# A change to a kernel

A Trainium2 kernel in raw Bass. Each change is traced through the code before it is run; then its result is given, and at the end why.

## The inputs

From the reference program:

~~~python
kernel_name = 'mk_gnn_resnorm_d2_gnn_r8_6b7390'
~~~

The reference program's inputs, by name, type and shape:

~~~text
x: float32 [1250, 512]
src: int32 [21250]
dst: int32 [21250]
edge_weight: float32 [21250]
node_vec1: float32 [1250, 1]
L0_gnn_f_w1: float32 [64, 16]
L0_gnn_f_b1: float32 [16]
L0_gnn_f_w2: float32 [16, 16]
L0_gnn_f_b2: float32 [16]
L0_gnn_s1_w: float32 [4, 16, 512]
L0_gnn_s1_b: float32 [4, 512]
L0_gnn_b1_w: float32 [4, 16, 512]
L0_gnn_b1_b: float32 [4, 512]
L0_gnn_wq: float32 [4, 512, 512]
L0_gnn_bq: float32 [4, 512]
L0_gnn_wk: float32 [4, 512, 512]
L0_gnn_bk: float32 [4, 512]
L0_gnn_wv: float32 [4, 512, 512]
L0_gnn_bv: float32 [4, 512]
L0_gnn_wo: float32 [4, 512, 512]
L0_gnn_bo: float32 [4, 512]
L0_gnn_s2_w: float32 [4, 16, 512]
L0_gnn_s2_b: float32 [4, 512]
L0_gnn_b2_w: float32 [4, 16, 512]
L0_gnn_b2_b: float32 [4, 512]
L0_gnn_m_w1: float32 [4, 512, 512]
L0_gnn_m_b1: float32 [4, 512]
L0_gnn_m_w2: float32 [4, 512, 512]
L0_gnn_m_b2: float32 [4, 512]
L1_gnn_weight: float32 [512, 512]
~~~

## The kernel

This version passes the check below. Parts that the changes do not touch are left out, as marked.

~~~python
from contextlib import ExitStack
import concourse.bass as bass
from concourse import mybir
ALU = mybir.AluOpType
ACT = mybir.ActivationFunctionType
AX = mybir.AxisListType
F32 = mybir.dt.float32
F32R = mybir.dt.float32r
BF16 = mybir.dt.bfloat16
F16 = mybir.dt.float16
I32 = mybir.dt.int32
P = 128
N = 1250
NT = -(-N // P)
NP = NT * P
LAST = N - (NT - 1) * P
D = 512
KT = D // P
H = 4
DH = D // H
LAYERS = 4
C16 = 16
# ... lines 23 to 27 left out
GK = 3
GE = GK * P
NG = -(-E // GE)
WIN = 28
SLOT = 128
CHUNK_G = 4
# ... lines 34 to 36 left out
UNROLL_G = 2 * CHUNK_G
# ... lines 38 to 42 left out
SLOTS = 6
STACK = SLOTS * C16 + 4
MB2_AT = 5
AHEAD_PIECES = KT + 2
S1, S2, B1, B2, BV, BO, MB2 = range(7)
KINDS, CKINDS = 7, 4
BIAS_ROWS = 3 * LAYERS * KT
BIG = 3.0e38
COND_PART = (0, 0, 0, 1, 1, 2)
WEIGHT_PART = (0, 1, 2, 0, 1, 0)
# ... lines 53 to 65 stand in the diff
TURN = (6.28125, 2029.0 / 2 ** 20, TWO_PI - 6.28125 - 2029.0 / 2 ** 20)
MAGIC = 1.5 * 2 ** 23
PI_IN = 3.1415925
# ... lines 69 to 79 left out
QKO = KT
MLP1 = QKO + 3 * H
MLP2 = MLP1 + KT
# ... lines 83 to 88 left out
PER = dict(
# ... lines 90 to 99 left out
    piece_hi=4 * H + 2 * KT, piece_split=4 * H + 2 * KT, pads_zero=3,
    bias_cur=1,
)
def build(nc, T, out):
    ctx = ExitStack()
    with ctx:
        def sb(name, shape, dt, c=ctx):
            return c.enter_context(nc.sbuf_tensor(name, shape, dt))
        def sem(name):
            return ctx.enter_context(nc.semaphore(name))
        w_dram = nc.dram_tensor("w_table", [NT, P, N], F32).ap()
        l_dram = nc.dram_tensor("l_table", [NT, P, N], F32).ap()
        w_stack = nc.dram_tensor("w_stack", [SLOTS, C16, CKINDS, LAYERS, D], BF16).ap()
        b_stack = nc.dram_tensor("b_stack", [3, KINDS, LAYERS, D], BF16).ap()
        ident = sb("ident", [P, P], F32)
        cstack = sb("cstack", [STACK, NP], BF16)
        stacks = sb("stacks_sb", [STACK, KINDS - 1, D], BF16)
# ... lines 117 to 124 left out
        drop = sb("drop", [P, 1], F32)
        nmax = sb("nmax", [P, 4], F32)
# ... lines 127 to 152 stand in the diff
            x0 = sb("x0", [P, NT, D], F32, fin)
        with ExitStack() as tables:
            CW = sb("CW", [P, 2, NT, N], F32, tables)
# ... lines 156 to 176 left out
        with ExitStack() as prep:
            rest_of_weights = sb("rest_of_weights", [P, V_HEAD], F32, prep)
            with ExitStack() as load:
                iota_i = sb("iota_i", [P, NP], I32, load)
# ... lines 181 to 197 left out
        with ExitStack() as fin:
            z_hi = sb("z_hi", [P, NT, D], F32R, fin)
            z_lo = sb("z_lo", [P, NT, D], F32R, fin)
        v_hi = sb("v_hi", [P, NT, D], F32R)
# ... lines 202 to 207 stand in the diff
                wpart = sb("wpart", [P, 3, NG, GK], BF16, prep)
        with ExitStack() as prep:
            row_part += [sb(f"row_part{i}", [KINDS + CKINDS * C16, LAYERS * D], BF16, prep) for i in (1, 2)]
            bias_rows = sb("bias_rows", [BIAS_ROWS, P], F32, prep)
# ... lines 212 to 218 left out
        with ExitStack() as prep:
# ... lines 220 to 222 left out
            iota_h = sb("iota_h", [P, NP], F16, prep)
# ... lines 224 to 228 left out
        prob = sb("prob", [P, 3, NP], F32)
        ps = ctx.enter_context(nc.psum_tensor("ps", [P, 8 * 512], F32))
        def bank(b, lo=0, hi=512):
            return ps[:, b * 512 + lo:b * 512 + hi]
        S = {name: sem(name) for name in PER}
        piece_in = [sem(f"piece_in{i}") for i in range(2)]
# ... lines 235 to 246 stand in the diff
        a_dist, a_onehot = sem("a_dist"), sem("a_onehot")
        e_win, e_parts, e_onehot, e_sum, e_count, e_chain = (sem(n) for n in ("e_win", "e_parts", "e_onehot", "e_sum", "e_count", "e_chain"))
        g_chain, g_onehot, g_sum = (sem(n) for n in ("g_chain", "g_onehot", "g_sum"))
# ... lines 250 to 256 stand in the diff
        fvar, x0_bn = sem("fvar"), sem("x0_bn")
        pool_passed, dve_passed, act_passed = sem("pool_passed"), sem("dve_passed"), sem("act_passed")
        z_ready, z_hi_done, z_split, pad_zero = (sem(n) for n in ("z_ready", "z_hi_done", "z_split", "pad_zero"))
# ... lines 260 to 266 stand in the diff
            return 7 if name in LATE_VALUES else (4, 7)[JOBS.index(name) % 2]
        def qk_bank(h, c):
# ... lines 269 to 271 left out
        def nt(t):
            return slice(t * P, (t + 1) * P)
        def y_tile(t):
            return yT[:, t, 0], yT[:, t, 1]
        def y_cols(k, lo, hi):
            return yT[:, lo // P:hi // P, 0, k, :], yT[:, lo // P:hi // P, 1, k, :]
        NCHUNKS = ((0, 512), (512, 1024), (1024, NP))
        def round_view(PT, n, r):
            b = bank(5 + n % 2)
            if r == 2:
                return (PT[:, 8:10, :].rearrange("p d (j c) -> p j d c", j=2),
                        b.rearrange("p (j d c) -> p j d c", j=2, d=2))
            j, d = ROUNDS[r][0]
            return PT[:, d:d + 4, j * P:(j + 1) * P], b.rearrange("p (d c) -> p d c", d=4)
        def pieces(h, g, r):
# ... lines 287 to 290 left out
            if r == 3 and g == 0:
                return [QKO + 3 * h + 2]
# ... lines 293 to 298 stand in the diff
                return raw, wv_hi[:, n, :], wv_lo[:, n, :]
            if n >= MLP1:
                which, t = divmod(n - MLP1, KT)
                return raw, mw_hi[which][:, t, :], mw_lo[which][:, t, :]
            what = (n - QKO) % 3
            if what == 2:
                return raw, wo_hi[:], wo_lo[:]
            return raw.rearrange("p (t n) -> p t n", t=KT), wqk_hi[:, what], wqk_lo[:, what]
        def store(sp, j):
            n = P if j < NT - 1 else LAST
            sp.wait_ge(res_ready, j + 1)
            sp.dma_start(out[j * P:j * P + n, :], res[0:n, j % 2, :]).then_inc(stored[j % 2], 16)
# ... lines 311 to 318 stand in the diff
                sp.dma_start(dst[0:FULL_G, :], src[0:rows].rearrange("(g e) -> g e", e=GE)).then_inc(loaded, 16)
# ... lines 320 to 328 stand in the diff
            for k, name in enumerate(("s1_w", "s2_w", "b1_w", "b2_w")):
                rows = slice(KINDS + k * C16, KINDS + (k + 1) * C16)
                sp.dma_start(row_raw[rows, :].rearrange("j (l d) -> j l d", l=LAYERS),
                             T["L0_gnn_" + name].rearrange("l j d -> j l d")).then_inc(rows_in, 16)
# ... lines 333 to 340 stand in the diff
            sp.wait_ge(row_parts, 3)
            for i, part in enumerate(WEIGHT_PART):
                for k in range(CKINDS):
                    sp.dma_start(w_stack[i, :, k].rearrange("j l d -> j (l d)"),
                                 row_part[part][KINDS + k * C16:KINDS + (k + 1) * C16, :]).then_inc(stack_out, 16)
            for part in range(3):
                sp.dma_start(b_stack[part].rearrange("k l d -> k (l d)"), row_part[part][0:KINDS, :]).then_inc(stack_out, 16)
            def load_stacks(l, w, b, loaded):
                sp.dma_start(stacks[0:SLOTS * C16, w, :],
                             w_stack[:, :, w, bass.ds(l, 1), :].rearrange("i j k o d -> (i j) k (o d)")).then_inc(loaded, 16)
                sp.dma_start(stacks[SLOTS * C16:SLOTS * C16 + 3, b, :],
                             b_stack[:, b, bass.ds(l, 1), :].rearrange("i k o d -> i k (o d)")).then_inc(loaded, 16)
            def start_rows(l):
# ... lines 354 to 385 stand in the diff
            sp.wait_ge(tables_done, 1)
            for i in range(3):
# ... lines 388 to 400 stand in the diff
            def layer(l, ahead):
                sp.wait_ge(S["m2_ready"], START + l * NT)
                load_stacks(l, slice(S2, CKINDS, 2), slice(S2, CKINDS, 2), stacks2_in)
                sp.dma_start(stacks[SLOTS * C16:SLOTS * C16 + 3, MB2_AT:MB2_AT + 1, :],
                             b_stack[:, MB2:KINDS, bass.ds(l, 1), :].rearrange("i k o d -> i k (o d)")).then_inc(stacks2_in, 16)
# ... lines 406 to 438 left out
        def _(pool):
            pool.memset(src_i[:], -1).then_inc(pre_set, 1)
            pool.memset(nil[:], 0.0).then_inc(iota_set, 1)
            pool.memset(ident[:], 0.0).then_inc(iota_set, 1)
            pool.iota(iota_i[:], [[1, NP]], base=0, channel_multiplier=0).then_inc(iota_set, 1)
# ... lines 444 to 461 stand in the diff
            def link(m):
# ... lines 463 to 501 stand in the diff
                pool.tensor_copy(cparts[:, :, 3, :], c32[:, 1]).then_inc(cond_parts, 1)
                link(pool.tensor_copy(cparts[:, :, 4, :], c32[:, 1]))
                pool.wait_ge(cond_parts, 1)
                link(pool.tensor_tensor(c32[:, 1], c32[:, 1], cparts[:, :, 3, :], ALU.subtract))
                pool.tensor_copy(cparts[:, :, 5, :], c32[:, 1]).then_inc(cond_parts, 1)
# ... lines 507 to 516 stand in the diff
                with pool.If(flag < 1):
                    pool.wait_ge(e_win, c + 1)
# ... lines 519 to 528 left out
            def layer(l, ahead):
# ... lines 530 to 540 left out
                def rest(n, after=0):
                    wait("piece_hi", after * PER["piece_hi"] + n + 1)
                    raw, hi, lo = piece_parts(n)
                    pool.tensor_tensor(lo, raw, hi.bitcast(F32), ALU.subtract).then_inc(S["piece_split"], 1)
# ... lines 545 to 553 left out
                    wait("h_relu", 0)
                    settled()
# ... lines 556 to 561 stand in the diff
                settled()
                for b in range(3):
                    pool.memset(prob[:, b, N:NP], 0.0).then_inc(S["pads_zero"], 1)
# ... lines 565 to 598 left out
            for n in range(2 * NT):
                i = n % 4
                pool.wait_ge(fstats, n + 1)
                pool.tensor_scalar(rs[:, i:i + 1], mv[:, i, 1:2], EPS, None, ALU.add).then_inc(fvar, 1)
                pool.wait_ge(fvar, n + 1)
                pool.tensor_tensor(rs[:, i:i + 1], rs[:, i:i + 1], half[:], ALU.pow).then_inc(frstd, 1)
# ... lines 605 to 612 stand in the diff
            def biases():
                act.wait_ge(bias_turned, 1)
                act.activation(bias_all[:].rearrange("p k l t -> p (k l t)"), bank(7, 0, BIAS_ROWS), ACT.Copy)\
                   .then_inc(bias_copied, 1)
            def row_hi(i):
                if i == 0:
                    act.wait_ge(rows_in, 16 * (KINDS + CKINDS))
                else:
                    act.wait_ge(rchain, i)
# ... lines 622 to 629 stand in the diff
            def silu(i):
                lo, hi = NCHUNKS[i]
                act.wait_ge(hraw, i + 1)
                act.activation(hcond[:, lo:hi], ps[0:C16, (6 + i % 2) * 512:(6 + i % 2) * 512 + hi - lo], ACT.Silu, bias=f_b1[:, 0:1])\
                   .then_inc(hsilu, 1)
            def cond_copy():
                act.wait_ge(cond_raw, 1)
                raw = bank(7, 0, NT * C16).rearrange("p (t c) -> p t c", c=C16)
                act.activation(c32[:, 0], raw, ACT.Copy).then_inc(cond_hi, 1)
                act.activation(cparts[:, :, 0:3, :], raw.unsqueeze(2).to_broadcast([P, NT, 3, C16]), ACT.Copy).then_inc(cond_hi, 1)
            def cond_stack():
                act.wait_ge(cond_turned, 1)
# ... lines 642 to 651 stand in the diff
                for work in between.get(n, ()):
                    work()
                if n % UNROLL_G == DVE_GROUP:
# ... lines 655 to 670 left out
            def log_counts(n):
                t = L_ORDER[n]
                act.activation(CW[:, 0, t, :], CW[:, 0, t, :], ACT.Ln, bias=tiny[:]).then_inc(mask_ln, 1)
                act.wait_ge(mask_ln, 2 * n + 1)
                if n >= 2:
                    act.wait_ge(mask_done, n - 1)
                act.activation(lneg[:, n % 2, :], CW[:, 0, t, :], ACT.Relu, bias=drop[:], scale=ABSENT / 40).then_inc(mask_ln, 1)
            def layer(l, ahead):
                def wait(name, n):
                    act.wait_ge(S[name], START + l * PER[name] + n)
                def y_hi_(n, after=0):
                    t = n % NT
                    wait("y_turned", after * PER["y_turned"] + n + 1)
                    if l == 0 and n < NT and not after:
                        weights_stored(t)
                    act.activation(y_tile(t)[0], bank(5 + n % 2).rearrange("p (k c) -> p k c", k=KT),
                                   ACT.Copy).then_inc(S["y_hi"], 1)
# ... lines 688 to 694 stand in the diff
                        at += hi - lo
                    m.then_inc(S["qk_hi"], 1)
# ... lines 697 to 736 left out
                def piece_hi(n, after=0):
# ... lines 738 to 746 left out
                    raw, hi, _ = piece_parts(n)
# ... lines 748 to 753 left out
                wait("m2_ready", 0)
                wait("bias_cur", 1)
# ... lines 756 to 761 stand in the diff
                        for n in ACT_L_AT.get(t, ()):
                            log_counts(n)
# ... lines 764 to 831 left out
            for j in range(NT):
                for r, (lo, hi) in enumerate(WT_ROUNDS):
# ... lines 834 to 837 left out
                    act.activation(WT_hi[:, j % 2, lo:hi, :], bank(5 + n % 2, 0, (hi - lo) * P).rearrange("p (k c) -> p k c", c=P),
                                   ACT.Copy).then_inc(wt_hi_done, 1)
        @block.vector
# ... lines 841 to 857 stand in the diff
            dve.tensor_copy(ef[:, 2, :], dst_i[:]).then_inc(dst_cast, 1)
            dve.wait_ge(dst_cast, 1)
            link(dve.tensor_reduce(gcol[:, 0:1], ef[:, 2, :], AX.X, ALU.min))
            link(dve.tensor_scalar(gcol[:, 0:1], gcol[:, 0:1], float(N - WIN), None, ALU.min))
            dve.tensor_scalar(ef[:, 1, :], ef[:, 2, :], gcol[:, 0:1], None, ALU.subtract).then_inc(off_made, 1)
            dve.wait_ge(off_made, 1)
            dve.tensor_reduce(gcol[:, 1:2], ef[:, 1, :], AX.X, ALU.max).then_inc(off_made, 1)
            cols = GK * NG
# ... lines 866 to 880 left out
            link(dve.tensor_copy(parts[2], wres[:]))
            turned(2, 3).then_inc(eplan, 1)
            link(dve.tensor_reduce(viol[:], grow[:, 1, :], AX.X, ALU.max))
# ... lines 884 to 889 stand in the diff
                                  iota_h[:, 0:WIN].unsqueeze(1).unsqueeze(1).to_broadcast([P, CHUNK_G, GK, WIN]),
# ... lines 891 to 896 left out
            flag = dve.value_load(grow_i[0:1, NG:NG + 1], min_val=0, max_val=1)
            with dve.If(flag < 1):
                window(0, slice(0, CHUNK_G))
                for j in range(AHEAD):
                    for b in range(GK if j == DVE_GROUP else GK - 1):
# ... lines 902 to 909 stand in the diff
                dve.bn_aggr(mv[:, t, :], bn[:, t % 2, :]).then_inc(S["stats_ready"], 1)
            def groups(i):
                for j in range(UNROLL_G):
                    dve.wait_ge(e_sum, START + i * UNROLL_G + j + 1)
                    base = dve.value_load(grow_i[0:1, bass.ds(i * UNROLL_G + j, 1)], min_val=0, max_val=N - WIN)
                    sums = ps[:, (j % 2) * 3 * 512:(j % 2) * 3 * 512 + NT * SLOT].rearrange("p (t s) -> p t s", s=SLOT)
                    sums = sums[:, :, 0:4 * WIN].rearrange("p t (k w) -> p k t w", k=4)
                    counts = CW[:, 0, :, bass.ds(base, WIN)]
                    weights = CW[:, 1, :, bass.ds(base, WIN)]
                    at = START + i * 3 * UNROLL_G + 3 * j
                    ahead = bass.ds(i * UNROLL_G + j + AHEAD, 1)
                    dve.wait_ge(e_chain, at)
                    dve.tensor_tensor(weights, weights, sums[:, 1], ALU.add).then_inc(e_chain, 1)
                    dve.wait_ge(e_count, START + i * UNROLL_G + j)
                    dve.tensor_tensor(counts, counts, sums[:, 0], ALU.add).then_inc(e_count, 1)
                    dve.wait_ge(e_chain, at + 1)
                    dve.tensor_tensor(weights, weights, sums[:, 2], ALU.add).then_inc(e_chain, 1)
                    sources(j + AHEAD, 0, ahead)
                    dve.wait_ge(e_chain, at + 2)
                    dve.tensor_tensor(weights, weights, sums[:, 3], ALU.add).then_inc(e_chain, 1)
                    sources(j + AHEAD, 1, ahead)
                    if (j + AHEAD) % UNROLL_G == DVE_GROUP:
                        sources(j + AHEAD, 2, ahead)
                    if j == 0:
# ... lines 934 to 948 stand in the diff
                with dve.Fori(0, NT) as s:
                    with dve.Fori(0, NG) as g:
                        for b in range(GK):
                            step = s * NG * GK + g * GK + b
# ... lines 953 to 963 left out
                            for k in range(2):
                                dst = CW[:, k, bass.ds(s, 1), :].rearrange("p o n -> p (o n)")
# ... lines 966 to 968 left out
            def log_table(n):
                t = L_ORDER[n]
                dve.wait_ge(mask_ln, 2 * n + 2)
                dve.scalar_tensor_tensor(out=CW[:, 0, t, :], in0=CW[:, 0, t, :], scalar=1.0 / SCALE, in1=lneg[:, n % 2, :],
                                         op0=ALU.mult, op1=ALU.subtract).then_inc(mask_done, 1)
# ... lines 974 to 1002 left out
            def layer(l, ahead):
# ... lines 1004 to 1049 left out
                def pt_lo_(h, g, r):
# ... lines 1051 to 1053 left out
                    lo, _ = round_view(PT_lo, n, r)
# ... lines 1055 to 1077 left out
                for t in range(2, NT):
# ... lines 1079 to 1081 left out
                        center(t + 2)
                    y_lo_(t)
# ... lines 1084 to 1090 stand in the diff
                    elif t == 3:
                        stats(NT - 1)
# ... lines 1093 to 1176 left out
            def first(l, step):
# ... lines 1178 to 1181 left out
                else:
                    center(step)
                    y_lo_(step - 2)
                    norm(step)
# ... lines 1186 to 1193 stand in the diff
            def flink(m):
                fn[0] += 1
# ... lines 1196 to 1260 left out
        def _(pe):
            def mm(o, a, b, start, stop):
                return pe.matmul(o, a, b, start=start, stop=stop)
# ... lines 1264 to 1268 left out
            cols = GK * NG
            def turn_edges(kind, b):
                for k in range(GK):
                    at = b * 512 + k * NG
# ... lines 1273 to 1282 left out
            pe.wait_ge(off_made, 2)
            for i in range(2):
# ... lines 1285 to 1301 stand in the diff
                    o = bank(7, t * C16, (t + 1) * C16)
                    mm(o, hcond[:, nt(t)], f_w2[:], True, False)
                    m = mm(o, f_one[:], f_b2[:], False, True)
                m.then_inc(cond_raw, 1)
            def turn_cond():
                pe.wait_ge(cond_parts, 2)
                for t in range(NT):
# ... lines 1309 to 1315 stand in the diff
                for work in between.get(n, ()):
                    work()
                with pe.If(flag < 1):
# ... lines 1319 to 1326 left out
                    for s in range(NT):
                        for b in range(GK):
                            at = (n % 2) * 3 * 512 + s * SLOT
# ... lines 1330 to 1334 left out
            with pe.Else():
                with pe.Fori(0, NT) as s:
                    with pe.Fori(0, NG) as g:
                        for b in range(GK):
                            step = s * NG * GK + g * GK + b
# ... lines 1340 to 1415 left out
                def values(t):
                    wait("y_split", t + 1)
                    job_bank_free(f"v{t}")
                    if t == 0:
                        wait("piece_split", QKO)
                    o = bank(job_bank(f"v{t}"))
                    mm(o, cstack[:, nt(t)], stacks[:, BV, :], True, False)
                    for k in range(KT):
                        m = mm3(o, yT[:, t, 0, k, :], yT[:, t, 1, k, :], wv_hi[:, k, :], wv_lo[:, k, :], False, k == KT - 1)
                    m.then_inc(S["v_ready"], 1)
# ... lines 1426 to 1676 left out
    T = {name: nc.dram_tensor(f"in_{name}_dram", a.shape, _mybir.dt.from_np(a.dtype), kind="ExternalInput").ap()
         for name, a in arrays.items()}
# ... lines 1679 to 1682 left out
~~~

## The check

Each version is built for the chip and then run in the instruction-level simulator with its race detector on. The run must end, and the outputs must be finite and agree with the reference within bounds. A version can fail by a data race, a semaphore race, a deadlock, NaN or inf, wrong values, a read of memory that it has not written, or a refusal by the build. The simulator fills memory that was never written with NaN and refuses most reads of bytes that still belong to an earlier tile. The race detector takes semaphore waits and drains, with what follows from them, as order. Queue order serves between TensorE's matmuls and transposes, except in the row-tile case below; on another engine it does not order a compute instruction's write after an earlier compute instruction's read, whatever the distance. It also counts as data races, when nothing orders them, two engines on one PSUM bank and 32-partition quadrant, reads included; two matmuls from different row tiles of one tiling mode into one bank and quadrant; and two Pool instructions in which different Q7 cores both read or both write the same 16 partitions, the cores being counted from each operand's start partition. A wait on an engine's compute instruction covers its earlier compute instructions. Most reads of SBUF or PSUM bytes last written under another tensor's name are refused, padding included.

## Change 1, to the kernel above

~~~diff
--- before.py
+++ after.py
@@ -53,13 +53,18 @@
 START = NT
 GAP = NT * N - 8 * NP
 V_HEAD = NT * N - NT * 2 * D
-ZERO_BY_DMA, ZERO_BY_POOL, ZERO_SOURCE = range(7), (7, 8), NT - 1
+ZERO_BY_DMA, ZERO_SOURCE = range(7), NT - 1
+ZERO_BY_POOL = ((1, 7), (1, 8), (0, 9))
+ZERO_BY_ACT = range(9)
 W_PARTS = ((0, 2), (8, 10), (2, 4), (4, 6), (6, 8))
 L_ORDER = (4, 5, 6, 7, 8, 0, 1, 2, 3, 9)
-L_FIRST = 5
-ACT_L_AT = {1: (2,), 2: (3,), 3: (4,), 4: (5, 6), 5: (7,), 6: (8,), 7: (9,)}
-DVE_L_AT = {2: (2, 3), 3: (4,), 4: (5,), 5: (6,), 6: (7,), 7: (8,), 8: (9,)}
-EARLY_STATS = 3
+L_STORE = (0, 0, 1, 1, 2, 3, 3, 3, 3, 3)
+L_STORES = (2, 2, 1, 5)
+QK_STORES = {0: (0,), 1: (1,), 4: (2,)}
+ACT_L_AT = {2: (3,), 3: (4,), 4: (5, 6), 5: (7,), 6: (8,), 7: (9,)}
+DVE_L_AT = {2: (3,), 3: (4,), 4: (5,), 5: (6,), 6: (7,), 7: (8,), 8: (9,)}
+EARLY_STATS = 5
+HALF = NP // 2
 DVE_GROUP = 0
 ACT_GROUPS = tuple(j for j in range(8) if j != DVE_GROUP)
 TWO_PI = 6.283185307179586
@@ -127,26 +132,26 @@
         rsum = sb("rsum", [P, 4], F32)
         rinv = sb("rinv", [P, 4], F32)
         rnorm = sb("rnorm", [P, 8], F32)
-        f_w1 = sb("f_w1", [64, C16], F32)
+        f_w1 = sb("f_w1", [P, C16], F32)
         f_w2 = sb("f_w2", [C16, C16], F32)
         f_b1 = sb("f_b1", [C16, 1], F32)
         f_b2 = sb("f_b2", [1, C16], F32)
         f_one = sb("f_one", [1, P], F32)
-        fcol = sb("fcol", [64, 3], F32)
-        fcol_i = sb("fcol_i", [64, 1], I32)
+        fcol = sb("fcol", [P, 3], F32)
+        fcol_i = sb("fcol_i", [P, 1], I32)
         with ExitStack() as prep:
             row_raw = sb("row_raw", [KINDS + CKINDS * C16, LAYERS * D], F32, prep)
             row_part = [sb("row_part0", [KINDS + CKINDS * C16, LAYERS * D], BF16, prep)]
         piece = sb("piece", [P, 2, D], F32)
         wqk_hi = sb("wqk_hi", [P, 2, KT, DH], F32R)
+        with ExitStack() as prep:
+            wqk_raw = sb("wqk_raw", [P, 2, KT, DH], F32, prep)
         wqk_lo = sb("wqk_lo", [P, 2, KT, DH], F32R)
         with ExitStack() as prep:
-            sin_a = sb("sin_a", [64, NP], F32, prep)
-            with ExitStack() as after_sines:
-                c32 = sb("c32", [P, 2, NT, C16], F32, after_sines)
-                cparts = sb("cparts", [P, NT, SLOTS, C16], BF16, after_sines)
-            sin_b = sb("sin_b", [64, NP], F32, prep)
-            sin_c = sb("sin_c", [64, NP], F32, prep)
+            sin_a = sb("sin_a", [P, HALF], F32, prep)
+            sin_b = sb("sin_b", [P, HALF], F32, prep)
+            c32 = sb("c32", [P, 2, NT, C16], F32, prep)
+            cparts = sb("cparts", [P, NT, SLOTS, C16], BF16, prep)
             hcond = sb("hcond", [C16, NP], F32, prep)
         x = sb("x", [P, NT, D], F32)
         with ExitStack() as fin:
@@ -202,6 +207,8 @@
         v_lo = sb("v_lo", [P, NT, D], F32R)
         with ExitStack() as start_of_layer:
             wv_hi = sb("wv_hi", [P, KT, D], F32R, start_of_layer)
+            with ExitStack() as prep:
+                wv_raw = sb("wv_raw", [P, KT, D], F32, prep)
             wv_lo = sb("wv_lo", [P, KT, D], F32R, start_of_layer)
             with ExitStack() as prep:
                 eT = sb("eT", [P, 4, GK, NG + UNROLL_G], F32, prep)
@@ -235,12 +242,12 @@
         stacks1_in, stacks2_in, bo_in = sem("stacks1_in"), sem("stacks2_in"), sem("bo_in")
         noise_in, f_in, bias_in, x_in, src_in, weight_in, dst_in = (
             sem(n) for n in ("noise_in", "f_in", "bias_in", "x_in", "src_in", "weight_in", "dst_in"))
-        pre_set, rows_in, rchain, row_parts, stack_out, stack_set = (
-            sem(n) for n in ("pre_set", "rows_in", "rchain", "row_parts", "stack_out", "stack_set"))
+        pre_set, rows_in, rchain, row_parts, stack_out, stack_set, ones_set = (
+            sem(n) for n in ("pre_set", "rows_in", "rchain", "row_parts", "stack_out", "stack_set", "ones_set"))
         pchain, dchain, f_set, sin_ready, emb_ready, hraw, hsilu = (
             sem(n) for n in ("pchain", "dchain", "f_set", "sin_ready", "emb_ready", "hraw", "hsilu"))
-        cond_raw, cond_hi, cond_parts, cond_turned, cstack_set, iota_set = (
-            sem(n) for n in ("cond_raw", "cond_hi", "cond_parts", "cond_turned", "cstack_set", "iota_set"))
+        cond_raw, cond_hi, cond_parts, cond_turned, cstack_set, iota_set, iota_cast = (
+            sem(n) for n in ("cond_raw", "cond_hi", "cond_parts", "cond_turned", "cstack_set", "iota_set", "iota_cast"))
         zero_source, zero_dma, zero_pool, zero_act = (sem(n) for n in ("zero_source", "zero_dma", "zero_pool", "zero_act"))
         src_cast, off_made, dst_cast, edges_turned, bias_turned, bias_copied, eplan = (
             sem(n) for n in ("src_cast", "off_made", "dst_cast", "edges_turned", "bias_turned", "bias_copied", "eplan"))
@@ -250,7 +257,7 @@
         tables_done, mask_ln, mask_done = (sem(n) for n in ("tables_done", "mask_ln", "mask_done"))
         w_stored = [sem(f"w_stored{i}") for i in range(len(W_PARTS))]
         x0_in = sem("x0_in")
-        l_stored1, l_stored2 = sem("l_stored1"), sem("l_stored2")
+        l_stored = [sem(f"l_stored{i}") for i in range(len(L_STORES))]
         l_in = [sem(f"l_in{i}") for i in range(LBUFS)]
         lw_in, lw_turned, lw_hi_done, lw_split = (sem(n) for n in ("lw_in", "lw_turned", "lw_hi_done", "lw_split"))
         fchain, fstats, frstd, x1_ready, x1_turned, x1_hi, x1_split = (sem(n) for n in ("fchain", "fstats", "frstd", "x1_ready", "x1_turned", "x1_hi", "x1_split"))
@@ -260,7 +267,7 @@
         wt_in = [sem(f"wt_in{i}") for i in range(3)]
         wt_turned, wt_hi_done, wt_split, agg_ready, agg_added, res_ready = (sem(n) for n in ("wt_turned", "wt_hi_done", "wt_split", "agg_ready", "agg_added", "res_ready"))
         stored = [sem(f"stored{i}") for i in range(2)]
-        counted = [*S.values(), e_sum, e_chain, e_count, g_chain, a_dist, a_onehot]
+        counted_groups = [e_sum, e_chain, e_count, g_chain, a_dist, a_onehot]
         def t_bank(n):
             return 5 + n % 2
         def job_bank(name):
@@ -293,6 +300,8 @@
             if r == 1 and 0 < g < 3 and h < H - 1:
                 return [QKO + 3 * (h + 1) + g - 1]
             return []
+        def first_raw(n):
+            return wv_raw[:, n, :] if n < QKO else wqk_raw[:, n - QKO]
         def piece_parts(n):
             raw = piece[:, n % 2, :]
             if n < QKO:
@@ -311,8 +320,6 @@
         block = ctx.enter_context(nc.Block())
         @block.sync
         def _(sp):
-            for s in counted:
-                sp.sem_inc(s, START)
             sp.wait_ge(pre_set, 2)
             rows = FULL_G * GE
             for dst, src, loaded in ((src_i[:], T["src"], src_in), (dst_i[:], T["dst"], dst_in), (ef[:, 3, :], T["edge_weight"], weight_in)):
@@ -320,9 +327,21 @@
                 sp.dma_start(dst[FULL_G:NG, 0:TAIL_E], src[rows:E].rearrange("(o e) -> o e", o=1)).then_inc(loaded, 16)
             sp.dma_start(dst_i[FULL_G:NG, TAIL_E:GE],
                          T["dst"][E - (GE - TAIL_E):E].rearrange("(o e) -> o e", o=1)).then_inc(dst_in, 16)
+            for s in counted_groups:
+                sp.sem_inc(s, START)
             sp.wait_ge(zero_source, 1)
             for t in ZERO_BY_DMA:
                 sp.dma_start(CW[:, 1, t, :], CW[:, 1, ZERO_SOURCE, :]).then_inc(zero_dma, 16)
+            zeros = CW[:, 1, ZERO_SOURCE, :].bitcast(BF16)
+            sp.dma_start(stacks[0:SLOTS * C16, CKINDS:KINDS - 1, :],
+                         zeros[0:SLOTS * C16, 0:(KINDS - 1 - CKINDS) * D].rearrange("p (k d) -> p k d", d=D)).then_inc(zero_dma, 16)
+            sp.dma_start(stacks[SLOTS * C16:STACK, S2 + 1:KINDS - 1, :],
+                         zeros[SLOTS * C16:STACK, 0:(KINDS - 2 - S2) * D].rearrange("p (k d) -> p k d", d=D)).then_inc(zero_dma, 16)
+            sp.wait_ge(ones_set, 1)
+            sp.dma_start(stacks[SLOTS * C16:STACK, S1:S2 + 1, :],
+                         cstack[SLOTS * C16:STACK, 0:2 * D].rearrange("p (k d) -> p k d", d=D)).then_inc(stack_set, 16)
+            for s in S.values():
+                sp.sem_inc(s, START)
             for i, name in enumerate(("L0_gnn_bq", "L0_gnn_bk", "L0_gnn_m_b1")):
                 rows = slice(i * LAYERS * KT, (i + 1) * LAYERS * KT)
                 sp.dma_start(bias_rows[rows, :], T[name].rearrange("l (t p) -> (l t) p", p=P)).then_inc(bias_in, 16)
@@ -333,8 +352,10 @@
             for k, name in enumerate(("s1_b", "s2_b", "b1_b", "b2_b", "bv", "bo", "m_b2")):
                 sp.dma_start(row_raw[k:k + 1, :], T["L0_gnn_" + name].rearrange("(o l) d -> o (l d)", o=1)).then_inc(rows_in, 16)
             sp.wait_ge(f_set, 2)
-            sp.dma_start(sin_a[:, 0:N], T["node_vec1"].rearrange("n o -> o n").broadcast_to([64, N])).then_inc(noise_in, 16)
-            sp.dma_start(f_w1[:], T["L0_gnn_f_w1"]).then_inc(f_in, 16)
+            noise = T["node_vec1"].rearrange("n o -> o n")
+            for i, (lo, hi) in enumerate(((0, HALF), (HALF, N))):
+                sp.dma_start(sin_a[i * 64:(i + 1) * 64, 0:hi - lo], noise[:, lo:hi].broadcast_to([64, hi - lo])).then_inc(noise_in, 16)
+                sp.dma_start(f_w1[i * 64:(i + 1) * 64, :], T["L0_gnn_f_w1"]).then_inc(f_in, 16)
             sp.dma_start(f_b1[:], T["L0_gnn_f_b1"].rearrange("(c o) -> c o", o=1)).then_inc(f_in, 16)
             sp.dma_start(f_w2[:], T["L0_gnn_f_w2"]).then_inc(f_in, 16)
             sp.dma_start(f_b2[:], T["L0_gnn_f_b2"].rearrange("(o c) -> o c", o=1)).then_inc(f_in, 16)
@@ -354,32 +375,31 @@
                 load_stacks(l, slice(S1, CKINDS, 2), slice(S1, BV + 1, 2), stacks1_in)
             def load_bo(l):
                 sp.dma_start(bo_rows[:], T["L0_gnn_bo"][bass.ds(l, 1), :].broadcast_to([P, D])).then_inc(bo_in, 16)
-            def load_piece(l, n):
-                sp.wait_ge(S["piece_split"], START + l * PER["piece_split"] + n - 1)
-                dst = piece[:, n % 2, :]
+            def piece_rows(l, n):
                 if QKO <= n < MLP1:
                     h, what = divmod(n - QKO, 3)
                     if what < 2:
                         w = T[("L0_gnn_wq", "L0_gnn_wk")[what]]
-                        src = w[bass.ds(l, 1), :, h * DH:(h + 1) * DH].rearrange("o (t p) n -> p (o t) n", p=P)
-                        dst = dst.rearrange("p (t n) -> p t n", t=KT)
-                    else:
-                        src = T["L0_gnn_wo"][bass.ds(l, 1), h * DH:(h + 1) * DH, :].rearrange("o p n -> p (o n)")
-                else:
-                    name, t = ("L0_gnn_wv", n) if n < QKO else (("L0_gnn_m_w1", n - MLP1) if n < MLP2 else ("L0_gnn_m_w2", n - MLP2))
-                    src = T[name][bass.ds(l, 1), t * P:(t + 1) * P, :].rearrange("o p n -> p (o n)")
-                sp.dma_start(dst, src).then_inc(piece_in[n % 2], 16)
-            sp.wait_ge(stack_set, 4)
+                        return w[bass.ds(l, 1), :, h * DH:(h + 1) * DH].rearrange("o (t p) n -> p (o t) n", p=P)
+                    return T["L0_gnn_wo"][bass.ds(l, 1), h * DH:(h + 1) * DH, :].rearrange("o p n -> p (o n)")
+                name, t = ("L0_gnn_wv", n) if n < QKO else (("L0_gnn_m_w1", n - MLP1) if n < MLP2 else ("L0_gnn_m_w2", n - MLP2))
+                return T[name][bass.ds(l, 1), t * P:(t + 1) * P, :].rearrange("o p n -> p (o n)")
+            def load_piece(l, n):
+                sp.wait_ge(S["piece_split"], START + l * PER["piece_split"] + n - 1)
+                dst = piece[:, n % 2, :]
+                if QKO <= n < MLP1 and (n - QKO) % 3 < 2:
+                    dst = dst.rearrange("p (t n) -> p t n", t=KT)
+                sp.dma_start(dst, piece_rows(l, n)).then_inc(piece_in[n % 2], 16)
+            sp.wait_ge(zero_dma, 16 * (len(ZERO_BY_DMA) + 2))
+            sp.wait_ge(stack_set, 16)
             sp.wait_ge(stack_out, 16 * (SLOTS * CKINDS + 3))
             start_rows(0)
-            for n in range(4):
-                load_piece(0, n)
+            for n in range(AHEAD_PIECES):
+                sp.dma_start(first_raw(n), piece_rows(0, n)).then_inc(piece_in[n % 2], 16)
             sp.wait_ge(cond_turned, 1)
             sp.dma_start(x[:, 0:NT - 1, :], T["x"][0:(NT - 1) * P, :].rearrange("(t p) d -> p t d", p=P)).then_inc(x_in, 16)
             sp.wait_ge(f_set, 3)
             sp.dma_start(x[0:LAST, NT - 1, :], T["x"][(NT - 1) * P:N, :]).then_inc(x_in, 16)
-            for n in range(4, AHEAD_PIECES):
-                load_piece(0, n)
             def store_weights(i):
                 lo, hi = W_PARTS[i]
                 sp.dma_start(w_dram[lo:hi].rearrange("t p n -> p t n"), CW[:, 1, lo:hi, :]).then_inc(w_stored[i], 16)
@@ -388,13 +408,11 @@
                 store_weights(i)
             for n, t in enumerate(L_ORDER):
                 sp.wait_ge(mask_done, n + 1)
-                sp.dma_start(l_dram[t], CW[:, 0, t, :]).then_inc(l_stored1 if n < L_FIRST else l_stored2, 16)
-                if n == 1:
-                    store_weights(3)
-                if n == L_FIRST - 1:
-                    store_weights(4)
-            sp.wait_ge(l_stored1, 16 * L_FIRST)
-            sp.wait_ge(l_stored2, 16 * (NT - L_FIRST))
+                sp.dma_start(l_dram[t], CW[:, 0, t, :]).then_inc(l_stored[L_STORE[n]], 16)
+                if n in (1, 2):
+                    store_weights(n + 2)
+            for i, count in enumerate(L_STORES):
+                sp.wait_ge(l_stored[i], 16 * count)
             for i in range(LBUFS):
                 sp.dma_start(Lr[:, i, 0:N], l_dram[i]).then_inc(l_in[i], 16)
             load_bo(0)
@@ -444,18 +462,19 @@
             pool.wait_ge(iota_set, 2)
             pool.affine_select(out=ident[:], in_=ident[:], pattern=[[-1, P]], compare_op=ALU.not_equal,
                                fill=1.0, base=0, channel_multiplier=1).then_inc(iota_set, 1)
-            for t in ZERO_BY_POOL:
-                pool.memset(CW[:, 1, t, :], 0.0).then_inc(zero_pool, 1)
-            pool.iota(fcol_i[0:32, :], [[0, 1]], base=1, channel_multiplier=1).then_inc(iota_set, 1)
+            for half_, t in ZERO_BY_POOL:
+                pool.memset(CW[:, half_, t, :], 0.0).then_inc(zero_pool, 1)
             pool.wait_ge(zero_pool, len(ZERO_BY_POOL))
-            pool.wait_ge(iota_set, 5)
-            pool.iota(fcol_i[32:64, :], [[0, 1]], base=1, channel_multiplier=1).then_inc(iota_set, 1)
-            pool.wait_ge(iota_set, 6)
+            pool.memset(cstack[SLOTS * C16:STACK, :], 1.0).then_inc(ones_set, 1)
+            pool.wait_ge(ones_set, 1)
+            for i in range(4):
+                pool.iota(fcol_i[32 * i:32 * i + 32, :], [[0, 1]], base=1, channel_multiplier=1).then_inc(iota_set, 1)
+                pool.wait_ge(iota_set, 5 + i)
             pool.memset(half[:], -0.5).then_inc(iota_set, 1)
             pool.memset(tiny[:], 2.0 ** -60).then_inc(iota_set, 1)
             pool.memset(drop[:], ABSENT / 40).then_inc(iota_set, 1)
             pool.memset(f_one[:], 1.0).then_inc(iota_set, 1)
-            pool.memset(sin_a[:, N:NP], 0.0).then_inc(f_set, 1)
+            pool.memset(sin_a[:, N - HALF:HALF], 0.0).then_inc(f_set, 1)
             pool.wait_ge(iota_set, 4)
             pool.tensor_copy(ident_b[:], ident[:]).then_inc(iota_set, 1)
             link_n = [0]
@@ -463,39 +482,10 @@
                 link_n[0] += 1
                 m.then_inc(pchain, 1)
                 pool.wait_ge(pchain, link_n[0])
-            def scaled(out, in_, by, op=ALU.mult):
-                link(pool.tensor_scalar(out, in_, by, None, op))
-            def phase():
-                pool.wait_ge(noise_in, 16)
-                pool.wait_ge(f_set, 2)
-                scaled(fcol[:, 0:1], fcol_i[:], TWO_PI / 16.0)
-                scaled(sin_a[:], sin_a[:], fcol[:, 0:1])
-                scaled(sin_b[:], sin_a[:], 1.0 / TWO_PI)
-                scaled(sin_b[:], sin_b[:], fcol[:, 1:2], ALU.add)
-            def turns():
-                scaled(sin_b[:], sin_b[:], MAGIC, ALU.add)
-                scaled(sin_b[:], sin_b[:], -MAGIC, ALU.add)
-            def less(c):
-                scaled(sin_c[:], sin_b[:], -c)
-                link(pool.tensor_tensor(sin_a[:], sin_a[:], sin_c[:], ALU.add))
-            def bounded():
-                scaled(sin_a[:], sin_a[:], fcol[:, 2:3], ALU.add)
-                scaled(sin_a[:], sin_a[:], PI_IN, ALU.min)
-                pool.tensor_scalar(sin_a[:], sin_a[:], -PI_IN, None, ALU.max).then_inc(sin_ready, 1)
-            def constants():
-                pool.memset(stacks[0:SLOTS * C16, CKINDS:KINDS - 1, :], 0.0).then_inc(stack_set, 1)
-                pool.wait_ge(stack_set, 1)
-                pool.memset(cstack[SLOTS * C16:STACK, :], 1.0).then_inc(stack_set, 1)
-                pool.memset(stacks[SLOTS * C16:STACK, S1:S2 + 1, :], 1.0).then_inc(stack_set, 1)
-                pool.memset(stacks[SLOTS * C16:STACK, S2 + 1:KINDS - 1, :], 0.0).then_inc(stack_set, 1)
-                pool.wait_ge(stack_set, 4)
-            def row_rest(i):
-                pool.wait_ge(row_parts, i + 1)
-                pool.tensor_tensor(row_raw[:], row_raw[:], row_part[i][:], ALU.subtract).then_inc(rchain, 1)
             def first_rest(n):
                 pool.wait_ge(S["piece_hi"], START + n + 1)
-                raw, hi, lo = piece_parts(n)
-                pool.tensor_tensor(lo, raw, hi.bitcast(F32), ALU.subtract).then_inc(S["piece_split"], 1)
+                _, hi, lo = piece_parts(n)
+                pool.tensor_tensor(lo, first_raw(n), hi.bitcast(F32), ALU.subtract).then_inc(S["piece_split"], 1)
             def cond_rest():
                 pool.wait_ge(cond_hi, 2)
                 link(pool.tensor_tensor(c32[:, 1], c32[:, 0], cparts[:, :, 0, :], ALU.subtract))
@@ -507,10 +497,7 @@
             def last_x():
                 pool.wait_ge(cond_turned, 1)
                 pool.memset(x[:, NT - 1, :], 0.0).then_inc(f_set, 1)
-            between = {1: (constants, phase), 2: (lambda: row_rest(0), turns), 3: (lambda: less(TURN[0]),),
-                       4: (lambda: row_rest(1),), 5: (lambda: less(TURN[1]),), 6: (lambda: less(TURN[2]), bounded),
-                       7: (lambda: first_rest(0), lambda: first_rest(1)), 10: (cond_rest,),
-                       11: (lambda: first_rest(2), lambda: first_rest(3)), 12: (last_x, lambda: first_rest(4), lambda: first_rest(5))}
+            between = {6: (cond_rest,), 9: (last_x,)}
             pool.wait_ge(eplan, 2)
             flag = pool.value_load(grow_i[0:1, NG:NG + 1], min_val=0, max_val=1)
             for c in range(NCH):
@@ -556,6 +543,10 @@
                 pool.tensor_copy(bias[:], bias_all[:, :, bass.ds(l, 1), :].rearrange("p k o t -> p k (o t)")).then_inc(S["bias_cur"], 1)
                 for t in range(NT - 1 if l else 0, NT):
                     rsqrt(t)
+                    if l == 0 and t == EARLY_STATS - 1:
+                        pool.wait_ge(tables_done, 1)
+                        for n in range(AHEAD_PIECES):
+                            first_rest(n)
                 wait("y_turned", NT)
                 if l == 0:
                     pool.wait_ge(mask_done, NT)
@@ -605,8 +596,12 @@
         @block.scalar
         def _(act):
             act.wait_ge(iota_set, 1)
-            for t in range(NT):
+            for t in ZERO_BY_ACT:
                 act.activation(CW[:, 0, t, :], nil[:].to_broadcast([P, N]), ACT.Copy).then_inc(zero_act, 1)
+                if t == 0:
+                    act.wait_ge(iota_set, 3)
+                    act.activation(iota_h[:], iota_i[:], ACT.Copy).then_inc(iota_cast, 1)
+            act.wait_ge(iota_cast, 1)
             def distance(group, q):
                 act.activation(dist[:, q % 2, :], iota_h[:], ACT.Abs, bias=eT[:, 0, GK - 1, group:group + 1], scale=-1.0)\
                    .then_inc(a_dist, 1)
@@ -622,8 +617,8 @@
                 act.activation(row_part[i][:], row_raw[:], ACT.Copy).then_inc(row_parts, 1)
             def first_hi(n):
                 act.wait_ge(piece_in[n % 2], 16 * (n // 2 + 1))
-                raw, hi, _ = piece_parts(n)
-                act.activation(hi, raw, ACT.Copy).then_inc(S["piece_hi"], 1)
+                _, hi, _ = piece_parts(n)
+                act.activation(hi, first_raw(n), ACT.Copy).then_inc(S["piece_hi"], 1)
             def sines():
                 act.wait_ge(sin_ready, 1)
                 act.activation(sin_a[:], sin_a[:], ACT.Sin).then_inc(emb_ready, 1)
@@ -642,10 +637,9 @@
                 for b, lo, hi in ((6, 0, 8 * P), (7, 8 * P, NP)):
                     act.activation(cstack[0:SLOTS * C16, lo:hi], bank(b).bitcast(BF16)[0:SLOTS * C16, 0:hi - lo], ACT.Copy)\
                        .then_inc(cstack_set, 1)
-            between = {2: (biases,), 3: (lambda: row_hi(0),), 9: (lambda: row_hi(1),), 17: (lambda: row_hi(2),),
-                       24: (lambda: first_hi(0), lambda: first_hi(1)), 28: (sines,), 29: (lambda: silu(0), lambda: silu(1)),
-                       32: (lambda: silu(2),), 35: (cond_copy,), 41: (lambda: first_hi(2), lambda: first_hi(3)), 43: (cond_stack,),
-                       47: (lambda: first_hi(4), lambda: first_hi(5))}
+            between = {4: (biases,), 6: (lambda: row_hi(0),), 12: (sines,), 14: (lambda: silu(0), lambda: silu(1)), 17: (lambda: silu(2),),
+                       20: (cond_copy,), 22: (lambda: row_hi(1),), 28: (lambda: row_hi(2),), 31: (cond_stack,),
+                       **{44 + 2 * n: (lambda n=n: first_hi(n),) for n in range(AHEAD_PIECES)}}
             act.wait_ge(eplan, 2)
             flag = act.value_load(grow_i[0:1, NG:NG + 1], min_val=0, max_val=1)
             for n in range(NG):
@@ -688,7 +682,8 @@
                 def qk_hi_(h, c):
                     wait("qk_ready", GROUPS * h + c + 1)
                     if l == 0 and h == 0:
-                        act.wait_ge(l_stored1, 16 * L_FIRST)
+                        for i in QK_STORES.get(c, ()):
+                            act.wait_ge(l_stored[i], 16 * L_STORES[i])
                     b, at = qk_bank(h, c), 0
                     for i, lo, hi in QK_PARTS[c]:
                         m = act.activation((q_hi, k_hi)[i][:, lo:hi], bank(b, at, at + hi - lo), ACT.Identity, bias=bias[:, i, h:h + 1])
@@ -756,6 +751,8 @@
                 for t in range(1, NT):
                     if t > 1:
                         y_hi_(t)
+                    elif l == 0:
+                        log_counts(2)
                     for name in JOBS_AT.get(t, ()):
                         job_hi(name)
                     if l == 0:
@@ -841,17 +838,17 @@
         def _(dve):
             dve.memset(ef[:, 3, :], 0.0).then_inc(pre_set, 1)
             dve.memset(CW[:, 1, ZERO_SOURCE, :], 0.0).then_inc(zero_source, 1)
-            dve.memset(fcol[0:32, 1:3], 0.0)
-            dve.memset(fcol[32:64, 1:2], 0.25)
-            dve.memset(fcol[32:64, 2:3], TWO_PI / 4).then_inc(f_set, 1)
+            for i in (0, 64):
+                dve.memset(fcol[i:i + 32, 1:3], 0.0)
+                dve.memset(fcol[i + 32:i + 64, 1:2], 0.25)
+                m = dve.memset(fcol[i + 32:i + 64, 2:3], TWO_PI / 4)
+            m.then_inc(f_set, 1)
             dve.memset(eT[:], -1.0).then_inc(dchain, 1)
             link_n = [1]
             def link(m):
                 link_n[0] += 1
                 m.then_inc(dchain, 1)
                 dve.wait_ge(dchain, link_n[0])
-            dve.wait_ge(iota_set, 3)
-            link(dve.tensor_copy(iota_h[:], iota_i[:]))
             dve.wait_ge(src_in, 32)
             dve.tensor_copy(ef[:, 0, :], src_i[:]).then_inc(src_cast, 1)
             dve.wait_ge(dst_in, 48)
@@ -884,6 +881,7 @@
             link(dve.tensor_copy(grow_i[:, 0:NG], grow[:, 0, :]))
             dve.tensor_scalar(grow_i[:, NG:NG + 1], viol[:], float(WIN), None, ALU.is_ge).then_inc(eplan, 1)
             dve.wait_ge(eplan, 2)
+            dve.wait_ge(iota_cast, 1)
             def window(c, first):
                 off = eT[:, 1, :, first].rearrange("p b g -> p g b")
                 dve.tensor_tensor(win[:, c, :, 0, :].rearrange("p (g b) w -> p g b w", b=GK),
@@ -902,8 +900,8 @@
                         sources(j, b, slice(j, j + 1))
             dve.wait_ge(zero_source, 1)
             dve.wait_ge(zero_pool, len(ZERO_BY_POOL))
-            dve.wait_ge(zero_act, NT)
-            dve.wait_ge(zero_dma, 16 * len(ZERO_BY_DMA))
+            dve.wait_ge(zero_act, len(ZERO_BY_ACT))
+            dve.wait_ge(zero_dma, 16 * (len(ZERO_BY_DMA) + 2))
             def first_stats(t):
                 dve.bn_stats(bn[:, t % 2, :], x[:, t, :]).then_inc(S["bn_done"], 1)
                 dve.wait_ge(S["bn_done"], START + t + 1)
@@ -934,15 +932,37 @@
                         window(1, bass.ds(i * UNROLL_G + CHUNK_G, CHUNK_G))
                     if j == CHUNK_G:
                         window(0, bass.ds(i * UNROLL_G + UNROLL_G, CHUNK_G))
+            def angles():
+                dve.wait_ge(noise_in, 32)
+                dve.wait_ge(f_set, 2)
+                dve.wait_ge(iota_set, 8)
+                link(dve.tensor_scalar(fcol[:, 0:1], fcol_i[:], TWO_PI / 16.0, None, ALU.mult))
+                link(dve.tensor_scalar(sin_a[:], sin_a[:], fcol[:, 0:1], None, ALU.mult))
+                link(dve.tensor_scalar(sin_b[:], sin_a[:], 1.0 / TWO_PI, None, ALU.mult))
+                link(dve.tensor_scalar(sin_b[:], sin_b[:], fcol[:, 1:2], None, ALU.add))
+                link(dve.tensor_scalar(sin_b[:], sin_b[:], MAGIC, None, ALU.add))
+                link(dve.tensor_scalar(sin_b[:], sin_b[:], -MAGIC, None, ALU.add))
+                for c in TURN:
+                    link(dve.scalar_tensor_tensor(out=sin_a[:], in0=sin_b[:], scalar=-c, in1=sin_a[:], op0=ALU.mult, op1=ALU.add))
+                link(dve.tensor_scalar(sin_a[:], sin_a[:], fcol[:, 2:3], PI_IN, ALU.add, ALU.min))
+                dve.tensor_scalar(sin_a[:], sin_a[:], -PI_IN, None, ALU.max).then_inc(sin_ready, 1)
+            def row_rest(i):
+                dve.wait_ge(row_parts, i + 1)
+                dve.tensor_tensor(row_raw[:], row_raw[:], row_part[i][:], ALU.subtract).then_inc(rchain, 1)
+            def early_stats():
+                dve.wait_ge(x_in, 32)
+                for t in range(EARLY_STATS):
+                    first_stats(t)
+            between = {1: (angles,), 2: (lambda: row_rest(0),), 3: (lambda: row_rest(1),), NG // UNROLL_G - 1: (early_stats,)}
+            for i in range(NG // UNROLL_G - 1):
+                for work in between.get(i, ()):
+                    work()
+                with dve.If(flag < 1):
+                    groups(i)
+            for work in between[NG // UNROLL_G - 1]:
+                work()
             with dve.If(flag < 1):
-                with dve.Fori(0, NG // UNROLL_G - 1) as i:
-                    groups(i)
-            dve.wait_ge(x_in, 32)
-            for t in range(EARLY_STATS):
-                first_stats(t)
-            with dve.If(flag < 1):
-                with dve.Fori(NG // UNROLL_G - 1, NG // UNROLL_G) as i:
-                    groups(i)
+                groups(NG // UNROLL_G - 1)
                 dve.wait_ge(e_chain, START + 3 * NG)
                 dve.wait_ge(e_count, START + NG)
             with dve.Else():
@@ -1084,7 +1104,7 @@
                     if t + 2 < NT:
                         norm(t + 2)
                     if l == 0:
-                        if t + 3 < NT:
+                        if EARLY_STATS <= t + 3 < NT:
                             stats(t + 3)
                         for n in DVE_L_AT.get(t, ()):
                             log_table(n)
@@ -1186,8 +1206,8 @@
             for step in range(4):
                 first(0, step)
                 if step in (1, 2):
-                    first_stats(EARLY_STATS + step - 1)
                     log_table(step - 1)
+            log_table(2)
             for l in range(LAYERS):
                 layer(l, l < LAYERS - 1)
             fn = [0]
@@ -1285,17 +1305,23 @@
                 at = 2 * 512 + cols + i * NG
                 m = pe.transpose(ps[0:1, at:at + NG], gcol[:, i:i + 1], ident[0:NG, 0:NG])
             m.then_inc(edges_turned, 1)
-            pe.wait_ge(bias_in, 48)
-            pe.transpose(bank(7, 0, BIAS_ROWS), bias_rows[:], ident[0:BIAS_ROWS, 0:BIAS_ROWS]).then_inc(bias_turned, 1)
+            def turn_biases():
+                pe.wait_ge(bias_in, 48)
+                pe.transpose(bank(7, 0, BIAS_ROWS), bias_rows[:], ident[0:BIAS_ROWS, 0:BIAS_ROWS]).then_inc(bias_turned, 1)
             def hidden_cond(i):
                 lo, hi = NCHUNKS[i]
                 if i == 0:
-                    pe.wait_ge(f_in, 16 * 4)
+                    pe.wait_ge(f_in, 16 * 5)
                     pe.wait_ge(emb_ready, 1)
                     pe.wait_ge(bias_copied, 1)
                 elif i == 2:
                     pe.wait_ge(hsilu, 1)
-                mm(ps[0:C16, (6 + i % 2) * 512:(6 + i % 2) * 512 + hi - lo], f_w1[:], sin_a[:, lo:hi], True, True).then_inc(hraw, 1)
+                for half_ in range(2):
+                    left, right = max(lo, half_ * HALF), min(hi, (half_ + 1) * HALF)
+                    if left < right:
+                        rows, at = slice(half_ * 64, half_ * 64 + 64), (6 + i % 2) * 512 - lo
+                        m = mm(ps[0:C16, at + left:at + right], f_w1[rows, :], sin_a[rows, left - half_ * HALF:right - half_ * HALF], True, True)
+                m.then_inc(hraw, 1)
             def make_cond():
                 pe.wait_ge(hsilu, 3)
                 for t in range(NT):
@@ -1309,7 +1335,8 @@
                     o = bank(6 + t // 8).bitcast(BF16)[0:SLOTS * C16, (t % 8) * P:(t % 8 + 1) * P]
                     m = pe.transpose(o, cparts[:, t].rearrange("p s c -> p (s c)"), ident_b[:])
                 m.then_inc(cond_turned, 1)
-            between = {29: (lambda: hidden_cond(0), lambda: hidden_cond(1)), 31: (lambda: hidden_cond(2),), 34: (make_cond,), 42: (turn_cond,)}
+            between = {3: (turn_biases,), 12: (lambda: hidden_cond(0), lambda: hidden_cond(1)), 15: (lambda: hidden_cond(2),), 18: (make_cond,),
+                       29: (turn_cond,)}
             pe.wait_ge(eplan, 2)
             flag = pe.value_load(grow_i[0:1, NG:NG + 1], min_val=0, max_val=1)
             for n in range(NG):
~~~

### Trace

1. The hunks, in order.
 - Constants: ZERO_BY_POOL becomes pairs, ZERO_BY_ACT is added, L stores are split over four semaphores, EARLY_STATS goes 3 to 5, and HALF = NP // 2 = 640.
 - Allocations: f_w1, fcol and fcol_i grow to 128 partitions. sin_a and sin_b become [128, 640], sin_c goes, and wqk_raw and wv_raw appear on the bytes of wqk_lo and wv_lo.
 - Semaphores: ones_set, iota_cast and the l_stored list are new; `counted` is split.
 - SP: the START increments move later, DMAs fill stacks, noise and f_w1 load in two halves, and the six first pieces go to raw buffers without waits.
 - Pool: constants, phase arithmetic and row rests leave; first_rest moves into layer 0.
 - ScalarE: it casts iota_h, and the between table changes. QK_STORES waits replace l_stored1.
 - VectorE: fcol memsets per half, angles, row_rest, early_stats; the Fori over groups is unrolled.
 - TensorE: turn_biases moves to group 3. hidden_cond splits columns over two 64-row halves.

2. Zeroing. Weights tiles 0 to 6 come by DMA, 7 and 8 from Pool, 9 from DVE. Counts tiles 0 to 8 come from ScalarE and 9 from Pool. DVE waits for 3 Pool, 9 ScalarE and 16 * 9 = 144 DMA increments. Seven tile DMAs and two stacks DMAs give 144. All 20 tiles are covered.

3. Stacks. Can the copies run outside their source? NP is 1280 and N is 1250, so a row of `zeros` holds 2500 bf16. The slices take (6 - 4) * 512 = 1024 and (7 - 2 - 1) * 512 = 2048. The ones source takes 1024 of 1280, after `sp.wait_ge(ones_set, 1)`. The source tile is only added to after DVE's wait for 144. All in range and ordered.

4. Noise. `pool.memset(sin_a[:, N - HALF:HALF], 0.0)` writes columns 610 to 639 on all 128 partitions. The first DMA writes columns 0 to 639 on partitions 0 to 63, the second 0 to 609 on 64 to 127. Is the overlap of memset and first DMA ordered? `sp.wait_ge(f_set, 2)` stands before the DMAs and takes both the DVE fcol increment and this memset. Closed. f_in gets two f_w1 loads and three others: 80, matching `16 * 5`.

5. Angles. fcol_i needs four iotas, at iota_set 5 to 8, each waited for in turn. DVE waits for iota_set 8, noise_in 32 and f_set 2, then links each dependent operation. fcol memsets start at partitions 0, 32, 64 and 96, and m increments after the last. The phase constants repeat per half, and the iota restarts each 32 partitions, so both halves carry the same frequencies. No value goes wrong here.

6. Moved START increments. The first S users, among them bn_done and piece_hi, are reached through x or piece DMAs that SP issues after the S loop. Group semaphores are raised before the zero DMAs. Group waits use thresholds above START that count SP's 10 as well as the engine increments already due, so a START wait does not pass without SP's part on the printed lines.

7. hidden_cond. The chunks are (0, 512), (512, 1024), (1024, 1280). Trip i = 0: half_ 0 gives columns 0 to 512 from rows 0 to 63 into bank 6; half_ 1 gives left 640, right 512, skipped. Trip i = 2: half_ 0 gives left 1024, right 640, skipped; half_ 1 gives 256 columns from rows 64 to 127 into bank 6, after `pe.wait_ge(hsilu, 1)`.

8. Trip i = 1 is the middle one. half_ 0: left = 512, right = 640. half_ 1: left = 640, right = 1024. Base is 7 * 512 - 512, so the outputs are columns 0 to 127 and 128 to 511 of bank 7, partitions 0 to 15. The first matmul takes `f_w1[rows, :]` and sin_a from partitions 0 to 63, the second both from partitions 64 to 127. Does anything stand between them? The loop body is only the slice arithmetic and `m = mm(...)`; `m.then_inc(hraw, 1)` comes after the loop, and the i = 1 branch has no wait at all.

9. Would queue order serve? The Trainium skill's tensor-engine page says a matmul's row tile follows the operands' start partition. K = 64 at partitions 0 and 64 gives row tiles 0 and 64 of one tiling mode, both with M = 16. Its PSUM page says two TensorE writes from different row tiles of one tiling mode into one bank × quadrant raise PSUM_COLLISION, disjoint columns being no defence, and that software must synchronise them. The check names the same pair as a race and exempts row tiles from queue order. Both writes fall in bank 7, quadrant 0. The pair is unordered.

10. Is this code reached? TensorE's between table runs both `hidden_cond(0)` and `hidden_cond(1)` at n = 12, outside the `pe.If(flag < 1)`, so on every input. Its waits are met: emb_ready from sines at ScalarE group 12 after sin_ready, bias_copied at group 4. PE at 12 needs only group work before it, and ScalarE's sines stand before its own group 12.

11. First pieces. SP issues n = 0 to 5 to `first_raw(n)` with no wait, three DMAs on each of piece_in[0] and piece_in[1]. `act.wait_ge(piece_in[n % 2], 16 * (n // 2 + 1))` for n = 0 asks 16 while pieces 2 and 4 may be in flight. The Trainium skill's DMA page warns that such a wait can pass on the later DMA's engine completions. Formerly load_piece waited on piece_split for each reuse. This is a second fault, of the semaphore kind. It comes later: these DMAs follow stack_out, which follows row_parts 3, reached at ScalarE group 28, and the waits stand at groups 44 to 54.

12. In-place rests. wqk_raw shares wqk_lo's bytes with equal shape, and wv_raw shares wv_lo's; each first_rest reads and writes the same addresses, so no neighbour is overwritten before its read.

13. Weighing. The bank 7 pair of step 8 happens on every run, near group 12, before the shared piece_in waits of step 11. The forecast is a data race between two matmuls of different row tiles in PSUM; a semaphore race is the next candidate should that pair escape.

Verdict before the run: it fails with a data race (chance of passing: 6 in 100).

### Result

The version failed with a data race.

~~~text
PsumBankConflict: PSUM bank conflict (core 0): PE WRITE(ps) and the earlier PE WRITE(ps) both use PSUM bank 7, partitions 0-31, and nothing orders them: the earlier instruction is PE instruction #377 and engine PE is only synchronized with PE instructions through #315. PSUM collision: two Tensor Engine matmuls from different row tiles (stationary operands at SBUF partitions 0 and 64, tiling mode 64x32) write the same PSUM bank quadrant (partitions 0-15 and 0-15) without ordering. The PE array runs different row tiles of one tiling mode concurrently; on trn2 this is NRT error 1004 (PSUM_COLLISION) at 4 or more fp32 columns per matmul and silently wrong sums at 1-2 columns.
Prior Instruction I-12211 :  PE Matmult out=[dt.float32@ps_set+3584:[[4096, 16], [1, 128]]] in=[dt.float32@sin_a_set+512:[[640, 64], [1, 128]], dt.float32@f_w1_set:[[16, 64], [1, 16]]] start_tensor_calc=True stop_tensor_calc=True tile_size=(64, 32) tile_position=(0, 0) 
Current Instruction I-12212 :  PE Matmult out=[dt.float32@ps_set+3712:[[4096, 16], [1, 384]]] in=[dt.float32@sin_a_set+40960:[[640, 64], [1, 384]], dt.float32@f_w1_set+1024:[[16, 64], [1, 16]]] start_tensor_calc=True stop_tensor_calc=True tile_size=(64, 32) tile_position=(64, 0)  update:S[hraw]++1
~~~

## Trying a fix

Steps 8 and 9 found this fault. I-12211 is trip i = 1 with half_ = 0, the 128 columns at 3584; I-12212 is half_ = 1, the 384 columns at 3712. Both write bank 7; PE needs a wait between them. Step 11's shared piece_in waits are mended too.

~~~diff
--- before.py
+++ after.py
@@ -245,6 +245,6 @@
         pre_set, rows_in, rchain, row_parts, stack_out, stack_set, ones_set = (
             sem(n) for n in ("pre_set", "rows_in", "rchain", "row_parts", "stack_out", "stack_set", "ones_set"))
-        pchain, dchain, f_set, sin_ready, emb_ready, hraw, hsilu = (
-            sem(n) for n in ("pchain", "dchain", "f_set", "sin_ready", "emb_ready", "hraw", "hsilu"))
+        pchain, dchain, f_set, sin_ready, emb_ready, hraw, hsilu, left_done = (
+            sem(n) for n in ("pchain", "dchain", "f_set", "sin_ready", "emb_ready", "hraw", "hsilu", "left_done"))
         cond_raw, cond_hi, cond_parts, cond_turned, cstack_set, iota_set, iota_cast = (
             sem(n) for n in ("cond_raw", "cond_hi", "cond_parts", "cond_turned", "cstack_set", "iota_set", "iota_cast"))
@@ -617,5 +617,5 @@
                 act.activation(row_part[i][:], row_raw[:], ACT.Copy).then_inc(row_parts, 1)
             def first_hi(n):
-                act.wait_ge(piece_in[n % 2], 16 * (n // 2 + 1))
+                act.wait_ge(piece_in[n % 2], 16 * (AHEAD_PIECES // 2))
                 _, hi, _ = piece_parts(n)
                 act.activation(hi, first_raw(n), ACT.Copy).then_inc(S["piece_hi"], 1)
@@ -1320,4 +1320,7 @@
                     left, right = max(lo, half_ * HALF), min(hi, (half_ + 1) * HALF)
                     if left < right:
+                        if left > lo:
+                            m.then_inc(left_done, 1)
+                            pe.wait_ge(left_done, 1)
                         rows, at = slice(half_ * 64, half_ * 64 + 64), (6 + i % 2) * 512 - lo
                         m = mm(ps[0:C16, at + left:at + right], f_w1[rows, :], sin_a[rows, left - half_ * HALF:right - half_ * HALF], True, True)
~~~

Only chunk 1 has left > lo, so left_done rises once, on its first matmul, and the second waits for that completion; hraw keeps its three increments. Each first_hi now waits for 48, all three DMAs of its parity, which SP issues without needing ScalarE's later groups. Reuse of piece_in follows piece_split, hence those waits. One semaphore is added. The remaining risk is a fault in the many rearranged or left-out lines that the early stop hid. Chance of passing: 66 in 100.

The patched version passed the check.

The run confirms that the version with all three hunks passes; it was not run on a chip. The `left_done` wait cures the fault and keeps the two-half layout, giving up the overlap of chunk 1's two matmuls. The `first_hi` hunk was not tested alone, so it is not proven. It makes each piece wait for all three DMAs of its parity. "Reuse of piece_in follows piece_split" rests on `load_piece`, whose later calls are left out.

## Why change 1 failed

The deciding rule stands on the Trainium skill's PSUM page and in the message: different row tiles of one tiling mode may not write one bank and quadrant without synchronisation, and disjoint columns do not help. A chip would be harmed: message and page both give error 1004 at 4 or more columns. Before the change f_w1 and sin_a were [64, ...] tensors read from partition 0, so each chunk was one matmul, and all three used the same row tile.

The trace in hindsight. The forecast was right. Step 8 decided it with the column split, and step 9 supplied the rule. Step 6 is false in "thresholds above START": in the first trip `at` is START + 0, so `dve.wait_ge(e_chain, at)` and the e_count wait ask for exactly START = 10, which SP's increment alone can meet. Step 6 also rests partly on left-out lines about the first users of S, and step 10 on left-out group work; the message settles that the pair is reached. Step 10 is also inexact in "needs only group work before it": TensorE runs `turn_biases`, with its wait on bias_in, at n = 3 before that point. The second fault, step 11, stands on printed lines: three DMAs share each piece_in. No run shows it, since none had the bank conflict mended and the old waits kept. The patched version lacks it: a wait for 48 is met only when all three have landed.

To carry over. When an operand is folded onto another partition range, list each matmul's start partition and its PSUM bank and quadrant. Two matmuls from different row tiles of one tiling mode that write one bank and quadrant must be ordered by completion, through a wait on the first, through other waits that already imply it or through an explicit drain. Moving the chunk edges to the fold splits the pair over two banks, and then only the reuse of a bank needs that order.
